# Attention output accumulation order, Q/state reload timing on the sync queue, and the layernorm statistics chain

A Trainium2 kernel in raw Bass, reviewed for correctness before it was run.

## The reference

~~~python
import numpy as np
import jax
import jax.numpy as jnp
def _softmax(x, axis=-1):
    return jax.nn.softmax(x, axis=axis)
def _gelu(x):
    return jax.nn.gelu(x, approximate=True)
def _silu(x):
    return jax.nn.silu(x)
def _sigmoid(x):
    return jax.nn.sigmoid(x)
def _layernorm(x, axis=-1, eps=1e-05):
    m = jnp.mean(x, axis=axis, keepdims=True)
    v = jnp.var(x, axis=axis, keepdims=True)
    return (x - m) / jnp.sqrt(v + eps)
def _scatter_add(tgt, idx, src, axis=0):
    return tgt.at[idx].add(src)
def _segment_sum(src, seg, n):
    return jax.ops.segment_sum(src, seg, n)
kernel_name = 'mk_macaron_d1_jaxref_r4_9fc58e'
def setup_inputs(seed: int=0):
    np.random.seed(seed)
    _w = jnp.asarray
    def _L0_attn_setup():
        import math
        import jax, jax.numpy as jnp
        import numpy as np
        N_HEAD = 16
        X_INT = -100.0
        Y_INT = 1.0
        POWER = 2
        DIVISOR = 1000.0
        def polymax(x):
            m = Y_INT / X_INT
            lin_cond = (x >= X_INT) & (x <= 0)
            x_lin = jnp.where(lin_cond, x, 0.0)
            lin = jnp.where(lin_cond, m * x_lin + Y_INT, 0.0)
            pos_cond = x > 0
            x_pos = jnp.where(pos_cond, x, 0.0)
            poly = jnp.where(pos_cond, x_pos ** POWER + Y_INT, 0.0)
            return (poly + lin) / DIVISOR
        key = jax.random.key(seed)
        k1, k2, k3 = jax.random.split(key, 3)
        B, T, C = (2, 512, 256)
        x = jax.random.normal(k1, (B, T, C), dtype=jnp.float32)
        W_attn = jax.random.normal(k2, (C, 3 * C), dtype=jnp.float32) * (1.0 / math.sqrt(C))
        W_proj = jax.random.normal(k3, (C, C), dtype=jnp.float32) * (1.0 / math.sqrt(C))
        return {'x': x, 'W_attn': W_attn, 'W_proj': W_proj}
    _L0_attn_in = _L0_attn_setup()
    def _L0_ffn_setup():
        import jax, jax.numpy as jnp
        import numpy as np
        key = jax.random.key(seed)
        k1, k2, k3, k4, k5 = jax.random.split(key, 5)
        d_in, d_out, r = (256, 256, 32)
        x = jax.random.normal(k1, (8, 2048, d_in), dtype=jnp.float32)
        W = jax.random.normal(k2, (d_out, d_in), dtype=jnp.float32) * (1.0 / np.sqrt(d_in))
        b = jax.random.normal(k3, (d_out,), dtype=jnp.float32) * 0.01
        V_r = jax.random.normal(k4, (d_in, r), dtype=jnp.float32) * (1.0 / np.sqrt(d_in))
        C = jax.random.normal(k5, (d_out, r), dtype=jnp.float32) * (1.0 / np.sqrt(r))
        return {'x': x, 'W': W, 'b': b, 'V_r': V_r, 'C': C}
    _L0_ffn_in = _L0_ffn_setup()
    _d = {'L0_attn_x': _L0_attn_in['x'], 'L0_attn_W_attn': _L0_attn_in['W_attn'], 'L0_attn_W_proj': _L0_attn_in['W_proj'], 'L0_ffn_W': _L0_ffn_in['W'], 'L0_ffn_b': _L0_ffn_in['b'], 'L0_ffn_V_r': _L0_ffn_in['V_r'], 'L0_ffn_C': _L0_ffn_in['C']}
    _x0 = _d['L0_attn_x']
    _d['L0_attn_x'] = jax.random.normal(jax.random.fold_in(jax.random.key(seed), 1), (4, 2048, 256), dtype=_x0.dtype)
    del _x0
    return _d
def reference(L0_attn_x, L0_attn_W_attn, L0_attn_W_proj, L0_ffn_W, L0_ffn_b, L0_ffn_V_r, L0_ffn_C):
    def _L0_attn_ref(x, W_attn, W_proj):
        import math
        import jax, jax.numpy as jnp
        import numpy as np
        N_HEAD = 16
        X_INT = -100.0
        Y_INT = 1.0
        POWER = 2
        DIVISOR = 1000.0
        def polymax(x):
            m = Y_INT / X_INT
            lin_cond = (x >= X_INT) & (x <= 0)
            x_lin = jnp.where(lin_cond, x, 0.0)
            lin = jnp.where(lin_cond, m * x_lin + Y_INT, 0.0)
            pos_cond = x > 0
            x_pos = jnp.where(pos_cond, x, 0.0)
            poly = jnp.where(pos_cond, x_pos ** POWER + Y_INT, 0.0)
            return (poly + lin) / DIVISOR
        B, T, C = x.shape
        H = N_HEAD
        hd = C // H
        qkv = x @ W_attn
        q, k, v = jnp.split(qkv, 3, axis=-1)
        q = q.reshape(B, T, H, hd).transpose(0, 2, 1, 3)
        k = k.reshape(B, T, H, hd).transpose(0, 2, 1, 3)
        v = v.reshape(B, T, H, hd).transpose(0, 2, 1, 3)
        att = jnp.einsum('bhid,bhjd->bhij', q, k) * (1.0 / math.sqrt(hd))
        causal = jnp.tril(jnp.ones((T, T), dtype=bool))
        att = jnp.where(causal[None, None], att, -jnp.inf)
        att = polymax(att)
        y = jnp.einsum('bhij,bhjd->bhid', att, v)
        y = y.transpose(0, 2, 1, 3).reshape(B, T, C)
        return y @ W_proj
    def _L0_ffn_ref(x, W, b, V_r, C):
        import jax, jax.numpy as jnp
        import numpy as np
        base = jnp.einsum('bsd,od->bso', x, W) + b
        correction = jnp.einsum('bsr,or->bso', jnp.einsum('bsd,dr->bsr', x, V_r), C)
        return base + correction
    x = L0_attn_x
    x = x + 0.5 * _L0_ffn_ref(_layernorm(x, axis=-1), L0_ffn_W, L0_ffn_b, L0_ffn_V_r, L0_ffn_C)
    x = x + _L0_attn_ref(_layernorm(x, axis=-1), L0_attn_W_attn, L0_attn_W_proj)
    x = x + 0.5 * _L0_ffn_ref(_layernorm(x, axis=-1), L0_ffn_W, L0_ffn_b, L0_ffn_V_r, L0_ffn_C)
    return x
_drawn_inputs = setup_inputs
def setup_inputs(seed=0):
    import zlib
    import numpy as np
    out = dict(_drawn_inputs(seed))
    spreads = {}
    factors = {'L0_ffn_b': 6.456}
    for name, (base, spread) in spreads.items():
        noise = np.random.default_rng([zlib.crc32(name.encode()), seed]).standard_normal(out[name].shape)
        drawn = base * np.exp(spread * noise) if base else spread * noise
        out[name] = jnp.asarray(drawn.astype(out[name].dtype))
    for name, factor in factors.items():
        out[name] = (out[name] * factor).astype(out[name].dtype)
    return out
~~~

## The kernel before

This version passed the check below.

Parts that the change does not touch are left out, as marked.

~~~python
from contextlib import ExitStack
from dataclasses import dataclass
import concourse.bass as bass
from concourse import mybir
F32 = mybir.dt.float32
BF16 = mybir.dt.bfloat16
ALU = mybir.AluOpType
ACT = mybir.ActivationFunctionType
AX = mybir.AxisListType
P = 128
BATCH, SEQ, DM = 4, 2048, 256
HEADS, HD = 16, 16
KC = DM // P
CH = 512
NB = CH // P
NCH = BATCH * SEQ // CH
CPB = SEQ // CH
QH = 4
QUADS = HEADS // QH
ITERS = BATCH * QUADS
RANK = 32
STRIP = 32
QD = QH * HD
QR = QD + 2
SPLITS = 3
PAIRS = [(0, 0), (0, 1), (0, 2), (1, 0), (1, 1), (2, 0)]
KROWS = len(PAIRS) * HD
EPS = 1e-5
SCALE = HD ** -0.5
X_INT = -100.0
SLOPE = 1.0 / X_INT
BOUND = 0.99 * -X_INT
DIVISOR = 1000.0
RISE = -SLOPE / 2
ONE = 1.0 - RISE * RISE
S_BUFS, RP_BUFS, L_BUFS = 2, 5, 5
LAG, SQUARE_LAG = 3, 1
TILES = []
# ... lines 39 to 42 left out
NT = len(TILES)
NHALF = 2 * NT
DIAG = [t for t, (c, kb, off) in enumerate(TILES) if kb >= NB * c]
FIRST = [min(t for t, x in enumerate(TILES) if x[0] == c) for c in range(CPB)]
LAST = [max(t for t, x in enumerate(TILES) if x[0] == c) for c in range(CPB)]
KEY_FIRST = [min(t for t, x in enumerate(TILES) if x[1] // NB == kc) for kc in range(CPB)]
KEY_LAST = [max(t for t, x in enumerate(TILES) if x[1] // NB == kc) for kc in range(CPB)]
OFF_DIAG = [t for t in range(NT) if t not in DIAG]
WHOLE = OFF_DIAG[3::4] + [t for t in DIAG if TILES[t][2] >= 2 * P]
def shared(T):
    return T % NT not in WHOLE
def act_raises(H):
    return shared(H // 2) and H % 2 == 1
def diag_index(T):
    return T // NT * len(DIAG) + DIAG.index(T % NT)
def diag_tile(D):
# ... lines 59 to 63 left out
PIECES = {"z1T": 1, "z2T": 1, "z3T": 1, "qT": 2, "k": 4, "kT": 1, "state": 1, "v": 4, "ffn": 4, "out": 4, "proj": 4}
EMPTIER = {"z1T": "act", "z2T": "act", "z3T": "act", "qT": "act", "k": "act", "kT": "act", "v": "act",
           "state": "dve", "ffn": "dve", "out": "dve", "proj": "dve"}
COUNT = {"z1T": 2, "z2T": 2, "z3T": 2, "qT": 2, "k": 2, "kT": 2, "state": NB, "v": 2, "ffn": 2, "out": 2, "proj": 2}
A_FULL = {"z1T": (32, 34), "ffn": (38, 42), "z2T": (61, 63), "ln1": 8, "ln2": 45}
B_FULL = {"qT": (0, 6), "k": (8, 12), "v": (16, 20), "kT": (46, 52), "state": (48, 54, 56, 58)}
C_FULL = {"proj": (24, 28), "ln3": 32, "z3T": (65, 67), "out": (71, 75)}
A_FIRST = {"z1T": (12, 13), "ffn": (14, 18), "z2T": (34, 35), "ln1": 0, "ln2": 22}
A_EARLY = {"z1T": (12, 13), "ffn": (16, 20), "z2T": (38, 39), "ln1": 0, "ln2": 24}
B_EARLY = {"qT": (0, 2), "k": (4, 8), "kT": (14, 15), "v": (24, 28), "state": (32, 33, 34, 35)}
C_HALF = {"proj": (0, 6), "ln3": 10, "z3T": (24, 26), "out": (28, 34)}
C_LATE = {"proj": (0, 4), "ln3": 8, "z3T": (20, 21), "out": (22, 26)}
C_SHORT = {"proj": (0, 4), "ln3": 8, "z3T": (20, 21), "out": (22, 26)}
HALVES_AFTER = 28
AGGR, SCALES, ROOT, NORM, BIAS = NB, NB + 3, NB + 4, NB + 4, 2 * NB + 4
@dataclass(eq=False)
class Job:
    kind: str
    chunk: int
    i: int
    start: int
    k: int = 0
    emptied: int = 0
    @property
# ... lines 88 to 92 left out
class Order:
    def __init__(self):
# ... lines 95 to 99 left out
        self.next_half = 0
    def stage(self, chunk, at, table):
        for kind, starts in table.items():
            if kind.startswith("ln"):
# ... lines 104 to 107 left out
    def put_halves(self, slots):
        for s in slots:
            assert s not in self.halves
            self.halves[s] = self.next_half
            self.next_half += 1
    def stretch(self, length, slots=()):
        self.put_halves([self.n + s for s in slots])
        at = self.n
# ... lines 116 to 134 left out
    def made(self, kind, chunk, i):
        return self.place[kind, chunk, i].k + 1
    def emptied(self, kind, chunk, i):
        x = self.place[kind, chunk, i]
        return x.who, x.emptied
def spread(first, last, n):
    return [first + (last - first) * i // n for i in range(n)]
def order():
    o = Order()
    at = o.stretch(36)
    o.stage(0, at, A_FIRST)
    starts = []
    for c, length in enumerate((40, 40, 40, 44, 48)):
        at = o.stretch(length)
        o.stage(c, at, B_EARLY)
        o.stage(c + 1, at, A_EARLY)
        starts.append(at + HALVES_AFTER)
    starts[CPB] = o.n
    for c in range(CPB):
        o.put_halves(spread(starts[c], starts[c + 1], 2 * (LAST[c] + 1 - FIRST[c])))
    for n in range(1, ITERS):
        at = o.stretch(NHALF, range(NHALF))
        if n + CPB < NCH:
            o.stage(n + CPB, at, B_FULL)
        if n + CPB + 1 < NCH:
            o.stage(n + CPB + 1, at, A_FULL)
        if CPB <= n < ITERS - CPB:
# ... lines 162 to 217 left out
ORDER = order()
EARLY = CPB + 1
def build(nc, x_in, w_attn, w_proj, ffn_w, ffn_b, ffn_v, ffn_c, out):
    ctx = ExitStack()
    with ctx:
        def sb(name, shape, dt=F32):
            return ctx.enter_context(nc.sbuf_tensor(name, shape, dt))
        def ps(name, shape, dt=F32):
            return ctx.enter_context(nc.psum_tensor(name, shape, dt))
        def sem(name):
            return ctx.enter_context(nc.semaphore(name))
# ... lines 229 to 231 left out
        x1_d = nc.dram_tensor("x1_scratch", [NCH * CH, DM], F32, kind="Internal").ap()
        part_d = nc.dram_tensor("part_scratch", [NCH, P, 2, KC, SPLITS, CH], BF16, kind="Internal").ap()
        qT_d = nc.dram_tensor("qT_scratch", [NCH, KC, P, CH], F32, kind="Internal").ap()
        v_d = nc.dram_tensor("v_scratch", [NCH, P, QUADS, NB, QD], F32, kind="Internal").ap()
        st_d = nc.dram_tensor("state_scratch", [BATCH, CPB * NB + 1, QR, HEADS * STRIP], F32, kind="Internal").ap()
        y_d = nc.dram_tensor("y_scratch", [DM, NCH * CH], F32, kind="Internal").ap()
        ident = sb("ident", [P, P])
        w_ffn = sb("w_ffn", [P, KC, DM])
        w_qkv = sb("w_qkv", [P, KC, 3 * DM])
        w_out = sb("w_out", [P, KC, DM])
        bias_half = sb("bias_half", [P, DM])
        smask = sb("smask", [QR, DM])
        slope_mask = sb("slope_mask", [P, 2, P])
        rise = sb("rise", [P, 1])
        qs = sb("qs", [KROWS, QH, SEQ], BF16)
        ks = sb("ks", [KROWS, QH, SEQ], BF16)
        vt = sb("vt", [P, SEQ // P, QD])
        qT = sb("qT", [QR, SEQ])
        st = sb("st", [QR, SEQ // P, QH * STRIP])
        rp = [sb(f"rp{i}", [P, QH, CH]) for i in range(RP_BUFS)]
        lin = [sb(f"lin{i}", [P, QH, P]) for i in range(L_BUFS)]
        x_sb = sb("x_sb", [P, NB, DM])
        x1 = sb("x1", [P, NB, DM])
        z = sb("z", [P, NB, DM])
# ... lines 256 to 267 left out
        x2 = [sb(f"x2_{i}", [P, NB, DM]) for i in range(2)]
        z3 = sb("z3", [P, NB, DM])
        z3T = zT
        w_in = z3[:, 0:KC, :]
        vr_in, c_in = [rp[0][:, i, 0:KC * RANK].rearrange("p (k r) -> p k r", k=KC) for i in range(2)]
        vrT, cT = [rp[1][0:RANK, i, 0:DM] for i in range(2)]
        LNS = ("ln1", "ln2", "ln3")
        bnst = {k: sb(f"bnst_{k}", [P, NB, 6]) for k in LNS}
        mv = {k: sb(f"mv_{k}", [P, NB, 2]) for k in LNS}
        var = {k: sb(f"var_{k}", [P, NB]) for k in LNS}
        sd = {k: sb(f"sd_{k}", [P, NB]) for k in LNS}
        rstd = {k: sb(f"rstd_{k}", [P, NB]) for k in LNS}
        shift = {k: sb(f"shift_{k}", [P, NB]) for k in LNS}
        qk_max = sb("qk_max", [P, NCH, 2 * KC])
        qk_top = sb("qk_top", [P, 2 * KC])
        qk_prod = sb("qk_prod", [P, KC])
        head_bound = sb("head_bound", [1, HEADS])
        bound = sb("bound", [1, 1])
        no_low = sb("no_low", [1, 1], mybir.dt.int32)
        score = [ps(f"score{i}", [P, 2, CH]) for i in range(S_BUFS)]
        y_ps = [ps(f"y_ps{i}", [P, CH]) for i in range(2)]
        bank = [ps(f"bank{i}", [P, CH]) for i in range(2)]
        ffn_loaded = sem("ffn_loaded")
        bias_loaded = sem("bias_loaded")
        qkv_loaded = sem("qkv_loaded")
        out_loaded = sem("out_loaded")
        ident_ready = sem("ident_ready")
        filled = sem("filled")
        first_q_stored = sem("first_q_stored")
        first_k_stored = sem("first_k_stored")
        const_ready = sem("const_ready")
        setup_pe = sem("setup_pe")
        setup_act = sem("setup_act")
        st_zero = sem("st_zero")
        job_done = sem("job_done")
        emptied = {"act": sem("emptied_act"), "dve": sem("emptied_dve")}
        x_loaded = sem("x_loaded")
        x1_stored = sem("x1_stored")
        v_stored = sem("v_stored")
        qT_stored = sem("qT_stored")
        parts_stored = sem("parts_stored")
        st_stored = sem("st_stored")
        c_loaded = sem("c_loaded")
        out_stored = sem("out_stored")
        xb_ready = sem("xb_ready")
        x2b_ready = sem("x2b_ready")
        stats_done = {k: sem(f"stats_{k}") for k in LNS}
        aggr_done = {k: sem(f"aggr_{k}") for k in LNS}
        var_done = {k: sem(f"var_done_{k}") for k in LNS}
        sd_done = {k: sem(f"sd_done_{k}") for k in LNS}
        rstd_done = {k: sem(f"rstd_done_{k}") for k in LNS}
        norm_ready = {k: sem(f"norm_ready_{k}") for k in LNS}
        z_ready = {k: sem(f"z_ready_{k}") for k in LNS}
        split_step = sem("split_step")
        st_added = sem("st_added")
        k_loaded = [sem(f"k_loaded{c}") for c in range(CPB)]
        q_loaded = [sem(f"q_loaded{c}") for c in range(CPB)]
        v_loaded = [sem(f"v_loaded{c}") for c in range(CPB)]
# ... lines 326 to 347 left out
        low_stored = sem("low_stored")
        waits_met = {e.engine: sem(f"waits_met_{i}") for i, e in enumerate((nc.gpsimd, nc.sync))}
        CONSTS, FILLED = 8, 4
        LOADS = len(PAIRS)
        BASE = 16
# ... lines 353 to 374 left out
        def split(eng, b, i, step):
            if step == 0:
                wait_emptied(eng, "qT" if i < KC else "kT", b, i % KC)
                if i == 0 and b > 0:
                    eng.wait_ge(parts_stored, b * 16)
# ... lines 380 to 390 left out
        SPLIT = (1, 6, 6)
# ... lines 392 to 400 left out
        def _(sp):
# ... lines 402 to 411 left out
            def load_k(n, kc, where):
# ... lines 413 to 415 left out
                for r, (_, k_part) in enumerate(PAIRS):
                    src = part_d[bass.ds(a, 1), bass.ds((g % 2) * QD, QD), 1, bass.ds(g // 2, 1), k_part, :]
                    sp.dma_start(ks[HD * r:HD * r + HD, :, cols],
                                 src.rearrange("o (u d) g t -> (o g d) u t", u=QH)).then_inc(where, 16)
            def load_v(n, kc, where):
                b, g = n // QUADS, n % QUADS
# ... lines 422 to 424 left out
            def load_q(n, c, where):
# ... lines 426 to 428 left out
                for r, (q_part, _) in enumerate(PAIRS):
                    src = part_d[bass.ds(a, 1), bass.ds((g % 2) * QD, QD), 0, bass.ds(g // 2, 1), q_part, :]
                    sp.dma_start(qs[HD * r:HD * r + HD, :, cols],
                                 src.rearrange("o (u d) g t -> (o g d) u t", u=QH)).then_inc(where, 16)
            def load_qT(n, c, where):
                b, g = n // QUADS, n % QUADS
# ... lines 435 to 449 left out
            def load_c(seq):
                c = seq % NCH
                b = c // CPB
                if seq < NCH:
                    last_window = (b * QUADS + QUADS - 1) * CPB + c % CPB
                    sp.wait_ge(y_stored[last_window % 2], (last_window // 2 + 1) * (16 * QH))
                    sp.wait_ge(x1_stored, (c + 1) * 16)
                if seq > 0:
# ... lines 458 to 460 left out
            def store_y(n, c):
                w = n * CPB + c
                sp.wait_ge(y_copied, w + 1)
                for h in range(QH):
                    sp.dma_start(y_d[(n % QUADS) * QD + h * HD:(n % QUADS) * QD + h * HD + HD,
                                     (n // QUADS) * SEQ + c * CH:(n // QUADS) * SEQ + c * CH + CH],
                                 y_sb[w % 2][STRIP * h:STRIP * h + HD, :]).then_inc(y_stored[w % 2], 16)
            at = {}
            def put(slot, what, *args):
                at.setdefault(slot, []).append((what, *args))
            for x in o.jobs:
# ... lines 472 to 491 left out
                    last_y = o.copy_slot[(x.chunk // CPB * QUADS + QUADS - 1) * CPB + x.chunk % CPB] if x.chunk < NCH else o.again
                    put(max(x.start - 12, last_y + 1), "c", x.chunk)
                if (x.kind, x.i) == ("out", 1):
                    put(x.empty_at + 1, "out", x.chunk)
            for n in range(ITERS):
                for c in range(CPB):
                    at.setdefault(o.copy_slot[n * CPB + c] + 1, []).insert(0, ("y", n, c))
                    if n + 1 < ITERS:
                        put(o.half_slot[2 * (n * NT + LAST[c]) + 1] + 2, "q", n + 1, c)
                        put(o.values_slot[n * NT + KEY_LAST[c]] + 1, "k", n + 1, c)
            def slot(s):
                for what, *args in at.get(s, ()):
                    if what == "x1":
                        a, = args
                        wait_emptied(sp, "ffn", a, 1)
                        if a + 1 < NCH:
                            sp.dma_start(x_sb[:], x_d[CH * (a + 1):CH * (a + 2), :].rearrange("(i p) d -> p i d", p=P)).then_inc(x_loaded, 16)
                        sp.dma_start(x1_d[CH * a:CH * a + CH, :].rearrange("(i p) d -> p i d", p=P), x1[:]).then_inc(x1_stored, 16)
                    if what == "qT":
                        b, = args
                        wait_emptied(sp, "qT", b, 1)
                        sp.dma_start(qT_d[b].rearrange("k p t -> p k t"), qkT[:, 0:KC, :]).then_inc(qT_stored, 16)
                    if what == "v":
# ... lines 515 to 531 left out
                    if what == "first q":
                        c, = args
                        cols = slice(CH * c, CH * c + CH)
                        if c == 0:
                            sp.wait_ge(filled, FILLED)
                        wait_emptied(sp, "qT", c, 0)
                        sp.dma_start(qT[1:QD + 1, cols], qkT[0:QD, 0, :]).then_inc(qT_loaded[c], 16)
                        sp.wait_ge(split_step, 12 * c + 3)
                        sp.dma_start(part_d[c, :, 0, 0], parts[:, 0, :, :]).then_inc(first_q_stored, 16)
# ... lines 541 to 552 left out
                    if what == "first st":
                        c, = args
                        sp.wait_ge(st_zero, 16 * BATCH)
                        sp.wait_ge(st_stored, (c + 1) * 16)
                        load_st(0, c, st_loaded[c])
                    if what == "q":
                        n, c = args
                        all_stored(n // QUADS * CPB + c + 1)
                        sp.wait_ge(qk_done, 2 * (2 * ((n - 1) * NT + LAST[c]) + 2))
                        sp.wait_ge(pv_done, (n - 1) * NT + FIRST[c] + 1)
                        load_q(n, c, q_loaded[c])
                        load_qT(n, c, qT_loaded[c])
                        load_st(n, c, st_loaded[c])
                    if what == "k":
                        n, c = args
                        sp.wait_ge(pv_done, (n - 1) * NT + KEY_LAST[c] + 1)
                        load_k(n, c, k_loaded[c])
                        load_v(n, c, v_loaded[c])
                    if what == "y":
                        store_y(*args)
                    if what == "c":
# ... lines 574 to 582 left out
            def correct(n):
# ... lines 584 to 589 left out
                for c in range(CPB):
# ... lines 591 to 595 left out
                    for dram, rows in strips:
                        sp.dma_start(dram, y_sb[1][rows, :]).then_inc(low_stored, 16)
                    wait_alone(sp, low_stored, (n * CPB + (c + 1)) * (16 * QH))
            lows(sp, correct, slot)
        @block.gpsimd
        def _(pool):
# ... lines 602 to 611 left out
            pool.affine_select(out=smask[:], in_=smask[:], compare_op=ALU.is_ge, fill=0.0, base=-1,
                               pattern=[[0, QUADS], [-HD, QH], [0, HD]], channel_multiplier=1).then_inc(const_ready, 1)
            pool.wait_ge(const_ready, 5)
            pool.affine_select(out=smask[:], in_=smask[:], compare_op=ALU.is_ge, fill=0.0, base=HD,
                               pattern=[[0, QUADS], [HD, QH], [0, HD]], channel_multiplier=-1).then_inc(const_ready, 1)
            by_parity = smask[:].rearrange("p (g e d) -> p g e d", g=KC, e=2)
            for odd in range(2):
# ... lines 619 to 622 left out
            pool.wait_ge(bias_loaded, 16)
            pool.tensor_scalar(bias_half[:], bias_half[:], 0.5, 0.0, ALU.mult, ALU.add).then_inc(bias_loaded, 1)
            pool.wait_ge(bias_loaded, 17)
            def normalise(k, src, dst, chunk, i):
# ... lines 627 to 636 left out
                if i == NB - 1:
                    ins.then_inc(z_ready[k], 1)
            def add_bias(k, x, ready, chunk, i):
                if i == 0:
                    pool.wait_ge(z_ready[k], chunk + 1)
                ins = pool.tensor_tensor(x[:, i, :], x[:, i, :], bias_half[:], ALU.add)
                if i == NB - 1:
# ... lines 644 to 648 left out
            def slot(s):
                H = o.halves.get(s)
                if H is not None and H % 2:
                    T = H // 2
# ... lines 653 to 678 left out
                for x in o.empties.get(s - 1, ()):
                    if x.kind == "state":
# ... lines 681 to 687 left out
                        if i == 0 and b % CPB == 0:
                            if b == 0:
                                pool.wait_ge(st_zero, 16 * BATCH)
                            pool.tensor_copy(heads[:, 0], add).then_inc(st_added, 1)
                        else:
                            pool.tensor_tensor(heads[:, i], heads[:, (i - 1) % NB], add, ALU.add).then_inc(st_added, 1)
            for s in range(o.again):
                slot(s)
# ... lines 696 to 705 left out
        def _(act):
# ... lines 707 to 709 left out
            def empty_weights():
                for k in range(KC):
                    act.wait_ge(setup_pe, 2 + k)
                    nc.scalar.activation(w_ffn[:, k, :], y_ps[k][:, 0:DM], ACT.Copy, scale=0.5).then_inc(setup_act, 1)
                act.wait_ge(const_ready, CONSTS)
                act.wait_ge(filled, FILLED)
            def empty(x):
# ... lines 717 to 732 left out
                if kind in ("qT", "kT"):
                    j = i if kind == "qT" else KC + i
                    if j == 0 and a > 0:
# ... lines 736 to 738 left out
                        if a <= CPB:
                            act.wait_ge(qT_loaded[a - 1], 16)
                            act.wait_ge(q_loaded[a - 1], 16 * LOADS)
                            act.wait_ge(k_loaded[a - 1], 16 * LOADS)
# ... lines 743 to 745 left out
            def copy_y(n, c):
                w = n * CPB + c
                act.wait_ge(pv_done, n * NT + LAST[c] + 1)
                if w >= 2:
                    act.wait_ge(y_stored[w % 2], (w // 2) * (16 * QH))
                nc.scalar.activation(y_sb[w % 2][:], y_ps[w % 2][:], ACT.Copy).then_inc(y_copied, 1)
            def slot(s):
                for x in o.empties.get(s, ()):
                    if x.who == "act":
                        empty(x)
                H = o.halves.get(s)
                if H is not None and act_raises(H):
                    T = H // 2
                    off = TILES[T % NT][2]
                    if T >= RP_BUFS:
                        act.wait_ge(pv_done, T - RP_BUFS + 1)
                    for v in range(2):
                        act.wait_ge(qk_done, 2 * H + v + 1)
                        nc.scalar.activation(rp[T % RP_BUFS][:, 2 + v, off:CH], score[H % S_BUFS][:, v, off:CH],
                                             ACT.Relu).then_inc(raised["act"], 1)
                        if is_diag(T):
                            D = diag_index(T)
                            if D >= L_BUFS:
                                act.wait_ge(pv_done, diag_tile(D - L_BUFS) + 1)
                            nc.scalar.activation(lin[D % L_BUFS][:, 2 + v, :], score[H % S_BUFS][:, v, off:off + P],
                                                 ACT.Copy, scale=SLOPE, bias=ONE).then_inc(lin_done["act"], 1)
                for T in o.squares.get(s, ()):
                    off = TILES[T % NT][2]
                    if is_diag(T):
                        act.wait_ge(masked, o.masked[T] + 1)
                    if shared(T):
                        wait_raised(act, 2 * T + 1)
                        part = rp[T % RP_BUFS][:, 2:4, off:CH]
                        nc.scalar.activation(part, part, ACT.Square, bias=rise[:]).then_inc(squared["act"], 1)
                    else:
                        wait_raised(act, 2 * T + 1)
                        whole = rp[T % RP_BUFS][:, :, off:CH]
                        nc.scalar.activation(whole, whole, ACT.Square).then_inc(squared["act"], 1)
                for b, i, step in split_at.get(s, ()):
                    if b >= EARLY and step == 1:
                        split(act, b, i, 1)
                for n, c in o.copies.get(s, ()):
                    copy_y(n, c)
                for k, chunk, step in o.steps.get(s, ()):
                    if step == ROOT:
                        act.wait_ge(var_done[k], chunk + 1)
                        nc.scalar.activation(sd[k][:], var[k][:], ACT.Sqrt).then_inc(sd_done[k], 1)
            for s in range(o.again):
                if s == o.place["z1T", 0, 0].empty_at:
                    empty_weights()
                slot(s)
            lows(act, lambda n: None, slot)
        @block.vector
        def _(dve):
            dve.sem_inc(low_added, BASE)
            nc.vector.memset(st_new[:], 0.0).then_inc(filled, 1)
            nc.vector.memset(k_sb[:], 1.0).then_inc(filled, 1)
            nc.vector.memset(qT[:], 1.0).then_inc(filled, 1)
            nc.vector.memset(y_sb[0][:], 0.0).then_inc(filled, 1)
            def aggregate(k, chunk):
                dve.wait_ge(stats_done[k], (chunk + 1) * NB)
                for i in range(NB):
                    nc.vector.bn_aggr(mv[k][:, i, :], bnst[k][:, i, :]).then_inc(aggr_done[k], 1)
                dve.wait_ge(aggr_done[k], (chunk + 1) * NB)
                nc.vector.tensor_scalar(var[k][:], mv[k][:, :, 1], EPS, None, ALU.add).then_inc(var_done[k], 1)
            def scales(k, chunk):
                dve.wait_ge(sd_done[k], chunk + 1)
                if chunk > 0:
                    dve.wait_ge(z_ready[k], chunk)
                nc.vector.reciprocal(rstd[k][:], sd[k][:]).then_inc(rstd_done[k], 1)
                dve.wait_ge(rstd_done[k], chunk + 1)
                nc.vector.scalar_tensor_tensor(shift[k][:], mv[k][:, :, 0], -1.0, rstd[k][:], ALU.mult, ALU.mult).then_inc(norm_ready[k], 1)
            def empty(x):
                kind, a, i, src = x.kind, x.chunk, x.i, bank[x.k % 2]
                done = emptied["dve"]
                two = src[:].rearrange("p (b d) -> p b d", b=2)
                dve.wait_ge(job_done, x.k + 1)
                if kind == "ffn":
                    if i == 0:
                        dve.wait_ge(xb_ready, a + 1)
                        if a > 0:
                            dve.wait_ge(x1_stored, a * 16)
                    nc.vector.tensor_tensor(x1[:, 2 * i:2 * i + 2, :], two, x_sb[:, 2 * i:2 * i + 2, :], ALU.add).then_inc(done, 1)
                if kind == "proj":
                    if i == 0:
# ... lines 831 to 833 left out
                    nc.vector.scalar_tensor_tensor(x2[a % 2][:, 2 * i:2 * i + 2, :], two, 1.0 / DIVISOR, x1c[:, 2 * i:2 * i + 2, :],
                                                   ALU.mult, ALU.add).then_inc(done, 1)
                if kind == "out":
                    if i == 0:
                        dve.wait_ge(x2b_ready, a + 1)
                    nc.vector.tensor_tensor(x2[a % 2][:, 2 * i:2 * i + 2, :], two, x2[a % 2][:, 2 * i:2 * i + 2, :], ALU.add).then_inc(done, 1)
                if kind == "state":
                    if a * NB + i >= 2:
                        dve.wait_ge(st_added, a * NB + i - 1)
                    nc.vector.tensor_tensor(st_add[i % 2][:], src[0:QR, 0:DM], smask[:], ALU.mult).then_inc(done, 1)
            def slot(s):
                for x in o.empties.get(s, ()):
                    if x.who == "dve":
                        empty(x)
                H = o.halves.get(s)
                if H is not None and not act_raises(H):
                    T, u = H // 2, H % 2
                    off = TILES[T % NT][2]
                    if u == 0 and T >= RP_BUFS:
                        dve.wait_ge(pv_done, T - RP_BUFS + 1)
                    for v in range(2):
                        dve.wait_ge(qk_done, 2 * H + v + 1)
                        nc.vector.tensor_scalar(rp[T % RP_BUFS][:, 2 * u + v, off:CH], score[H % S_BUFS][:, v, off:CH],
                                                0.0, RISE, ALU.max, ALU.add).then_inc(raised["dve"], 1)
                        if is_diag(T):
                            D = diag_index(T)
                            if u == 0 and D >= L_BUFS:
                                dve.wait_ge(pv_done, diag_tile(D - L_BUFS) + 1)
                            nc.vector.scalar_tensor_tensor(lin[D % L_BUFS][:, 2 * u + v, :], score[H % S_BUFS][:, v, off:off + P],
                                                           ONE / SLOPE, slope_mask[:, 0, :], ALU.add, ALU.mult).then_inc(lin_done["dve"], 1)
                for x in o.empties.get(s - 1, ()):
                    if x.kind in ("qT", "kT"):
# ... lines 866 to 872 left out
                for k, chunk, step in o.steps.get(s, ()):
# ... lines 874 to 879 left out
                    if 0 <= step < NB:
                        nc.vector.bn_stats(bnst[k][:, step, :], x[:, step, :]).then_inc(stats_done[k], 1)
                    if step == AGGR:
                        aggregate(k, chunk)
# ... lines 884 to 889 left out
            dve.wait_ge(bounded, NCH * 2 * KC)
            nc.vector.tensor_reduce(qk_top[:], qk_max[:].rearrange("p c g -> p g c"), AX.X, ALU.max).then_inc(bound_ready, 1)
            dve.wait_ge(bound_ready, 1)
            nc.vector.tensor_tensor(qk_prod[:], qk_top[:, 0:KC], qk_top[:, KC:2 * KC], ALU.mult).then_inc(bound_step, 1)
            dve.wait_ge(bound_transposed, 1)
            nc.vector.tensor_reduce(head_bound[:], bank[0][0:1, 0:DM].rearrange("p (h d) -> p h d", h=HEADS), AX.X, ALU.add).then_inc(bound_ready, 1)
            dve.wait_ge(bound_ready, 2)
            nc.vector.tensor_reduce(bound[:], head_bound[:], AX.X, ALU.max).then_inc(bound_ready, 1)
            dve.wait_ge(bound_ready, 3)
            nc.vector.tensor_scalar(no_low[:], bound[:], BOUND, None, ALU.is_lt).then_inc(bound_ready, 1)
            def correct(n):
                for h in range(NHALF):
# ... lines 902 to 904 left out
                    dve.wait_ge(low_scored, n * NHALF + (h + 1))
                    nc.vector.tensor_scalar(line, sc, -SLOPE, -1.0, ALU.mult, ALU.add).then_inc(low_line, 1)
                    dve.wait_ge(low_line, n * NHALF + (h + 1))
                    nc.vector.scalar_tensor_tensor(rp[1][:, 0:2, off:CH], sc, X_INT, line,
                                                   ALU.is_lt, ALU.mult).then_inc(low_ready, 1)
                    if h == 2 * LAST[c] + 1:
                        dve.wait_ge(low_summed, n * CPB + (c + 1))
                        dve.wait_ge(low_y_loaded, (n * CPB + (c + 1)) * (16 * QH))
                        nc.vector.tensor_tensor(y_sb[1][:], y_ps[0][:], y_sb[0][:], ALU.add).then_inc(low_added, 1)
            lows(dve, correct, slot)
        @block.tensor
        def _(pe):
            def mm(*args, start=True, stop=True):
                return nc.tensor.matmul(*args, start=start, stop=stop, skip_group_check=True)
            def strips(dst, w, src, start=True, stop=True):
                for j in range(0, w.shape[-1], STRIP):
                    part = slice(j, min(j + STRIP, w.shape[-1]))
                    ins = mm(dst[part], w[:, part], src, start=start, stop=stop)
                return ins
            pe.wait_ge(ident_ready, 2)
            pe.wait_ge(ffn_loaded, 16 * 3)
            for k in range(KC):
                nc.tensor.transpose(score[0][0:32, 0, P * k:P * k + P], vr_in[:, k, :], ident[:])
                ins = nc.tensor.transpose(score[0][0:32, 0, DM + P * k:DM + P * k + P], c_in[:, k, :], ident[:])
            ins.then_inc(setup_pe, 1)
            pe.wait_ge(setup_act, 2)
            for k in range(KC):
                for j in range(KC):
                    dst = y_ps[k][:, P * j:P * j + P]
                    mm(dst, w_in[:, j, P * k:P * k + P], ident[:], start=True, stop=False)
                    ins = mm(dst, vrT[:, P * k:P * k + P], cT[:, P * j:P * j + P], start=False, stop=True)
                ins.then_inc(setup_pe, 1)
            def transposes(dst, src, i):
                for blk in range(NB):
                    ins = nc.tensor.transpose(dst[:, P * blk:P * blk + P], src[:, blk, P * i:P * i + P], ident[:])
                return ins
            def job(x, piece):
# ... lines 942 to 948 left out
                if kind in ("z1T", "z2T", "z3T"):
                    name = {"z1T": "ln1", "z2T": "ln2", "z3T": "ln3"}[kind]
                    if first:
                        pe.wait_ge(z_ready[name], a + 1)
                    ins = transposes(dst, z3 if kind == "z3T" else z, i)
                if kind in ("ffn", "out", "proj", "v", "k"):
# ... lines 955 to 1000 left out
                                 qs[:, head, CH * c + off:CH * c + CH])
                    ins.then_inc(qk_done, 1)
            def values(T):
                n, t = T // NT, T % NT
                c, kb, off = TILES[t]
                w = n * CPB + c
                y = y_ps[w % 2]
                if t == KEY_FIRST[kb // NB]:
                    pe.wait_ge(v_loaded[kb // NB], (n + 1) * 16)
                if t == FIRST[c]:
                    pe.wait_ge(qT_loaded[c], (n + 1) * 16)
                    pe.wait_ge(st_loaded[c], (n + 1) * 16)
                    if w >= 2:
                        pe.wait_ge(y_copied, w - 1)
                    for m in range(NB):
                        strips(y[:, P * m:P * m + P], st[:, NB * c + m, :], qT[:, CH * c + P * m:CH * c + P * m + P],
                               start=m == 0, stop=False)
                if t in DIAG:
                    wait_lin(pe, 2 * T)
                    wait_lin(pe, 2 * T + 1)
                    if shared(T):
                        pe.wait_ge(masked, o.masked[T] + 2)
                for who, value in o.squared[T].items():
                    if value:
                        pe.wait_ge(squared[who], value)
                for head in range(QH):
                    ins = mm(y[STRIP * head:STRIP * head + HD, off:CH], vt[:, kb, HD * head:HD * head + HD],
                             rp[T % RP_BUFS][:, head, off:CH], start=False, stop=t == LAST[c])
                if t in DIAG:
                    for head in range(QH):
                        ins = mm(y[STRIP * head:STRIP * head + HD, off:off + P], vt[:, kb, HD * head:HD * head + HD],
                                 lin[diag_index(T) % L_BUFS][:, head, :], start=False, stop=t == LAST[c])
                ins.then_inc(pv_done, 1)
            def slot(s):
                if s in o.halves:
                    score_half(o.halves[s])
                if s in o.values:
                    values(o.values[s])
                for x, piece in o.pieces.get(s, ()):
                    job(x, piece)
            for s in range(o.again):
                slot(s)
            pe.wait_ge(bound_step, 1)
            for who in ("act", "dve"):
                pe.wait_ge(emptied[who], sum(x.who == who and x.chunk < NCH for x in o.jobs))
            for g in range(KC):
                ins = nc.tensor.transpose(bank[0][0:1, P * g:P * g + P], qk_prod[:, g:g + 1], ident[:])
# ... lines 1048 to 1070 left out
_INS = ['L0_attn_x', 'L0_attn_W_attn', 'L0_attn_W_proj', 'L0_ffn_W', 'L0_ffn_b', 'L0_ffn_V_r', 'L0_ffn_C']
_OUTS = [((BATCH, SEQ, DM), 'float32')]
def kernel(**inputs):
# ... lines 1074 to 1079 left out
    for name in _INS:
        a = _np.ascontiguousarray(inputs[name])
        arrays[f"in_{name}_dram"] = a
        args.append(nc.dram_tensor(f"in_{name}_dram", a.shape, _mybir.dt.from_np(a.dtype), kind="ExternalInput").ap())
    for i, (shape, dtype) in enumerate(_OUTS):
        dt = _mybir.dt.from_np(_np.dtype(dtype))
        args.append(nc.dram_tensor(f"out_{i}_dram", shape, dt, kind="ExternalOutput").ap())
# ... lines 1087 to 1090 left out
~~~

## The change

The value products of a query chunk now open the PSUM group of `y_ps`, and the linear state product closes it at the chunk's last tile, on 16-row head slices instead of 32-row strips. The tensor engine therefore needs `qT` and `st` only late, so their reload moves to a new "st" slot, while the `qs` reload no longer waits for value work. In the layernorm, the epsilon add is folded into the Sqrt as a per-partition bias, which removes one vector instruction and its semaphore from each chunk, and the step offsets are re-spaced. The early schedule constants become tables with the same numbers.

~~~diff
--- before.py
+++ after.py
@@ -73,10 +73,11 @@
 B_EARLY = {"qT": (0, 2), "k": (4, 8), "kT": (14, 15), "v": (24, 28), "state": (32, 33, 34, 35)}
 C_HALF = {"proj": (0, 6), "ln3": 10, "z3T": (24, 26), "out": (28, 34)}
 C_LATE = {"proj": (0, 4), "ln3": 8, "z3T": (20, 21), "out": (22, 26)}
 C_SHORT = {"proj": (0, 4), "ln3": 8, "z3T": (20, 21), "out": (22, 26)}
-HALVES_AFTER = 28
-AGGR, SCALES, ROOT, NORM, BIAS = NB, NB + 3, NB + 4, NB + 4, 2 * NB + 4
+HALVES_AFTER = (28, 28, 28, 28)
+LENGTHS = (36, 40, 40, 40, 44, 48)
+AGGR, SCALES, ROOT, NORM, BIAS = NB, NB + 4, NB + 2, NB + 5, 2 * NB + 5
 @dataclass(eq=False)
 class Job:
     kind: str
     chunk: int
@@ -140,17 +141,18 @@
 def spread(first, last, n):
     return [first + (last - first) * i // n for i in range(n)]
 def order():
     o = Order()
-    at = o.stretch(36)
+    at = o.stretch(LENGTHS[0])
     o.stage(0, at, A_FIRST)
     starts = []
-    for c, length in enumerate((40, 40, 40, 44, 48)):
+    for c, length in enumerate(LENGTHS[1:]):
         at = o.stretch(length)
         o.stage(c, at, B_EARLY)
         o.stage(c + 1, at, A_EARLY)
-        starts.append(at + HALVES_AFTER)
-    starts[CPB] = o.n
+        if c < CPB:
+            starts.append(at + HALVES_AFTER[c])
+    starts.append(o.n)
     for c in range(CPB):
         o.put_halves(spread(starts[c], starts[c + 1], 2 * (LAST[c] + 1 - FIRST[c])))
     for n in range(1, ITERS):
         at = o.stretch(NHALF, range(NHALF))
@@ -242,8 +244,9 @@
         bias_half = sb("bias_half", [P, DM])
         smask = sb("smask", [QR, DM])
         slope_mask = sb("slope_mask", [P, 2, P])
         rise = sb("rise", [P, 1])
+        eps = sb("eps", [P, 1])
         qs = sb("qs", [KROWS, QH, SEQ], BF16)
         ks = sb("ks", [KROWS, QH, SEQ], BF16)
         vt = sb("vt", [P, SEQ // P, QD])
         qT = sb("qT", [QR, SEQ])
@@ -273,9 +276,8 @@
         vrT, cT = [rp[1][0:RANK, i, 0:DM] for i in range(2)]
         LNS = ("ln1", "ln2", "ln3")
         bnst = {k: sb(f"bnst_{k}", [P, NB, 6]) for k in LNS}
         mv = {k: sb(f"mv_{k}", [P, NB, 2]) for k in LNS}
-        var = {k: sb(f"var_{k}", [P, NB]) for k in LNS}
         sd = {k: sb(f"sd_{k}", [P, NB]) for k in LNS}
         rstd = {k: sb(f"rstd_{k}", [P, NB]) for k in LNS}
         shift = {k: sb(f"shift_{k}", [P, NB]) for k in LNS}
         qk_max = sb("qk_max", [P, NCH, 2 * KC])
@@ -292,8 +294,9 @@
         qkv_loaded = sem("qkv_loaded")
         out_loaded = sem("out_loaded")
         ident_ready = sem("ident_ready")
         filled = sem("filled")
+        y_cleared = sem("y_cleared")
         first_q_stored = sem("first_q_stored")
         first_k_stored = sem("first_k_stored")
         const_ready = sem("const_ready")
         setup_pe = sem("setup_pe")
@@ -312,9 +315,8 @@
         xb_ready = sem("xb_ready")
         x2b_ready = sem("x2b_ready")
         stats_done = {k: sem(f"stats_{k}") for k in LNS}
         aggr_done = {k: sem(f"aggr_{k}") for k in LNS}
-        var_done = {k: sem(f"var_done_{k}") for k in LNS}
         sd_done = {k: sem(f"sd_done_{k}") for k in LNS}
         rstd_done = {k: sem(f"rstd_done_{k}") for k in LNS}
         norm_ready = {k: sem(f"norm_ready_{k}") for k in LNS}
         z_ready = {k: sem(f"z_ready_{k}") for k in LNS}
@@ -497,8 +499,9 @@
                 for c in range(CPB):
                     at.setdefault(o.copy_slot[n * CPB + c] + 1, []).insert(0, ("y", n, c))
                     if n + 1 < ITERS:
                         put(o.half_slot[2 * (n * NT + LAST[c]) + 1] + 2, "q", n + 1, c)
+                        put(o.values_slot[n * NT + LAST[c]] + 1, "st", n + 1, c)
                         put(o.values_slot[n * NT + KEY_LAST[c]] + 1, "k", n + 1, c)
             def slot(s):
                 for what, *args in at.get(s, ()):
                     if what == "x1":
@@ -558,10 +561,12 @@
                     if what == "q":
                         n, c = args
                         all_stored(n // QUADS * CPB + c + 1)
                         sp.wait_ge(qk_done, 2 * (2 * ((n - 1) * NT + LAST[c]) + 2))
-                        sp.wait_ge(pv_done, (n - 1) * NT + FIRST[c] + 1)
                         load_q(n, c, q_loaded[c])
+                    if what == "st":
+                        n, c = args
+                        sp.wait_ge(pv_done, (n - 1) * NT + LAST[c] + 1)
                         load_qT(n, c, qT_loaded[c])
                         load_st(n, c, st_loaded[c])
                     if what == "k":
                         n, c = args
@@ -787,32 +792,33 @@
                 for n, c in o.copies.get(s, ()):
                     copy_y(n, c)
                 for k, chunk, step in o.steps.get(s, ()):
                     if step == ROOT:
-                        act.wait_ge(var_done[k], chunk + 1)
-                        nc.scalar.activation(sd[k][:], var[k][:], ACT.Sqrt).then_inc(sd_done[k], 1)
+                        act.wait_ge(aggr_done[k], (chunk + 1) * NB)
+                        nc.scalar.activation(sd[k][:], mv[k][:, :, 1], ACT.Sqrt, bias=eps[:]).then_inc(sd_done[k], 1)
             for s in range(o.again):
                 if s == o.place["z1T", 0, 0].empty_at:
                     empty_weights()
                 slot(s)
             lows(act, lambda n: None, slot)
         @block.vector
         def _(dve):
             dve.sem_inc(low_added, BASE)
+            nc.vector.memset(eps[:], EPS)
+            for k in range(KC):
+                nc.vector.memset(y_ps[k][:], 0.0).then_inc(y_cleared, 1)
             nc.vector.memset(st_new[:], 0.0).then_inc(filled, 1)
             nc.vector.memset(k_sb[:], 1.0).then_inc(filled, 1)
             nc.vector.memset(qT[:], 1.0).then_inc(filled, 1)
             nc.vector.memset(y_sb[0][:], 0.0).then_inc(filled, 1)
             def aggregate(k, chunk):
                 dve.wait_ge(stats_done[k], (chunk + 1) * NB)
+                if chunk > 0:
+                    dve.wait_ge(z_ready[k], chunk)
                 for i in range(NB):
                     nc.vector.bn_aggr(mv[k][:, i, :], bnst[k][:, i, :]).then_inc(aggr_done[k], 1)
-                dve.wait_ge(aggr_done[k], (chunk + 1) * NB)
-                nc.vector.tensor_scalar(var[k][:], mv[k][:, :, 1], EPS, None, ALU.add).then_inc(var_done[k], 1)
             def scales(k, chunk):
                 dve.wait_ge(sd_done[k], chunk + 1)
-                if chunk > 0:
-                    dve.wait_ge(z_ready[k], chunk)
                 nc.vector.reciprocal(rstd[k][:], sd[k][:]).then_inc(rstd_done[k], 1)
                 dve.wait_ge(rstd_done[k], chunk + 1)
                 nc.vector.scalar_tensor_tensor(shift[k][:], mv[k][:, :, 0], -1.0, rstd[k][:], ALU.mult, ALU.mult).then_inc(norm_ready[k], 1)
             def empty(x):
@@ -927,8 +933,9 @@
                 nc.tensor.transpose(score[0][0:32, 0, P * k:P * k + P], vr_in[:, k, :], ident[:])
                 ins = nc.tensor.transpose(score[0][0:32, 0, DM + P * k:DM + P * k + P], c_in[:, k, :], ident[:])
             ins.then_inc(setup_pe, 1)
             pe.wait_ge(setup_act, 2)
+            pe.wait_ge(y_cleared, KC)
             for k in range(KC):
                 for j in range(KC):
                     dst = y_ps[k][:, P * j:P * j + P]
                     mm(dst, w_in[:, j, P * k:P * k + P], ident[:], start=True, stop=False)
@@ -1006,16 +1013,10 @@
                 w = n * CPB + c
                 y = y_ps[w % 2]
                 if t == KEY_FIRST[kb // NB]:
                     pe.wait_ge(v_loaded[kb // NB], (n + 1) * 16)
-                if t == FIRST[c]:
-                    pe.wait_ge(qT_loaded[c], (n + 1) * 16)
-                    pe.wait_ge(st_loaded[c], (n + 1) * 16)
-                    if w >= 2:
-                        pe.wait_ge(y_copied, w - 1)
-                    for m in range(NB):
-                        strips(y[:, P * m:P * m + P], st[:, NB * c + m, :], qT[:, CH * c + P * m:CH * c + P * m + P],
-                               start=m == 0, stop=False)
+                if t == FIRST[c] and w >= 2:
+                    pe.wait_ge(y_copied, w - 1)
                 if t in DIAG:
                     wait_lin(pe, 2 * T)
                     wait_lin(pe, 2 * T + 1)
                     if shared(T):
@@ -1024,13 +1025,21 @@
                     if value:
                         pe.wait_ge(squared[who], value)
                 for head in range(QH):
                     ins = mm(y[STRIP * head:STRIP * head + HD, off:CH], vt[:, kb, HD * head:HD * head + HD],
-                             rp[T % RP_BUFS][:, head, off:CH], start=False, stop=t == LAST[c])
+                             rp[T % RP_BUFS][:, head, off:CH], start=t == FIRST[c], stop=False)
                 if t in DIAG:
                     for head in range(QH):
                         ins = mm(y[STRIP * head:STRIP * head + HD, off:off + P], vt[:, kb, HD * head:HD * head + HD],
-                                 lin[diag_index(T) % L_BUFS][:, head, :], start=False, stop=t == LAST[c])
+                                 lin[diag_index(T) % L_BUFS][:, head, :], start=False, stop=False)
+                if t == LAST[c]:
+                    pe.wait_ge(qT_loaded[c], (n + 1) * 16)
+                    pe.wait_ge(st_loaded[c], (n + 1) * 16)
+                    for m in range(NB):
+                        for head in range(QH):
+                            ins = mm(y[STRIP * head:STRIP * head + HD, P * m:P * m + P],
+                                     st[:, NB * c + m, STRIP * head:STRIP * head + HD],
+                                     qT[:, CH * c + P * m:CH * c + P * m + P], start=False, stop=m == NB - 1)
                 ins.then_inc(pv_done, 1)
             def slot(s):
                 if s in o.halves:
                     score_half(o.halves[s])
~~~

## The check

The check is the build for the chip, then a run in the instruction-level simulator with its race detector on. The run must end, and the outputs must be finite and agree with the reference within bounds. The ways it can end:

A. it passes
B. a data race: two accesses to the same memory (SBUF, PSUM or DRAM) that nothing orders, a PSUM bank conflict among them
C. a semaphore race: a wait that different increments can meet, or an increment or clear that is not ordered with a wait and can change what the wait sees
D. deadlock or hang: instructions wait on each other for ever, whether the build finds the cycle, the simulator stops, or the run times out
E. NaN or inf turns up in an output or on the way
F. wrong values: finite, but they differ from the reference by more than the check allows
G. a read of memory that was never written or still holds another tile's data, or an access out of bounds
H. the build refuses the kernel: no space, an operand or instruction that the hardware rules do not allow, or a check of the builder such as low-precision accumulation
I. the chip stops the program with an error

## The review, before the run

**PSUM group in `y_ps`.** The opener is now the value matmul with `start=t == FIRST[c]`, one per head at partitions 0, 32, 64 and 96. By the Trainium skill's PSUM page, a start clears bits for one bank in the written quadrants only, so head 1 does not clear head 0. The old `start=m==0` strips already relied on this.

Every later write of the chunk uses `start=False` on the same 16 rows. If the first tile had `off > 0`, the unwritten columns would have clear bits and be overwritten by their first product, so the sum is right in any tile order. `pv_done` hangs on the final `ins`, which at `LAST[c]` is the last state matmul.

**Padding rows 16–31 of each strip.** The old strips wrote them; now no value or state matmul does, yet `copy_y` reads all of `y_ps[w % 2][:]`. The memsets fill both banks, and the weight setup then overwrites columns 0–255 with finite numbers. Order: two increments of `y_cleared`, then `pe.wait_ge(y_cleared, KC)` with KC = 2, then PE order and `pv_done` to ACT. A start clears bits, not data. `store_y` takes only `STRIP * h:STRIP * h + HD`, so the leftovers never leave the chip.

**Bank reuse.** `t == FIRST[c] and w >= 2` still waits for `y_copied` at `w - 1`, which covers the copy of window w-2.

**`qT` and `st` reload.** The reader is now the last tile. The "st" slot waits for `pv_done` at `(n - 1) * NT + LAST[c] + 1`, which includes that read. PE waits for `(n + 1) * 16`, and only one load per semaphore is in flight.

The DRAM side needs `all_stored`, which stays in "q". "q" sits at the second half's slot + 2 and "st" at the values slot + 1. Values follow the scores, and on a tie "q" is put first, so SP reaches `all_stored` first.

**`qs` reload.** Its only constraint on overwriting the buffer is the score reads: `2 * (2 * ((n - 1) * NT + LAST[c]) + 2)` is four increments per tile through `LAST[c]`. Dropping the `pv_done` wait is safe.

**Deadlock.** SP blocks on a value tile one slot earlier, the pattern "k" already uses. PE needs the reloaded data about NHALF slots later. For n = 0 the state is needed later than before. ROOT at step 6 now precedes SCALES at 8; formerly it followed SCALES. NORM covers 9–12 and BIAS 13–16. `z1T` at 12 or later and the bias consumers can at most wait briefly for Pool.

**Layernorm buffers.** `mv` is now read by ACT too. The next `aggregate` waits for `z_ready[k]` at `chunk`, reached through normalise, scales and `sd_done`, so that read is over. The same wait, earlier in DVE order, still protects `rstd` and `shift`. `sd` is overwritten only after `aggr_done` of the new chunk, which follows the old reciprocal. DVE no longer waits for its own `aggr_done`, but `scales` reads `mv` after `sd_done`, and ACT had waited for `(chunk + 1) * NB`.

**`eps`.** This is the place that deserves the least trust: `memset(eps[:], EPS)` has no increment. ACT reads it after `aggr_done`, carried by much later DVE instructions. Completion within an engine is in order, and the passing code relies on that where only the last normalise increments `z_ready`.

**Shapes and numerics.** The state operand is [66, 16] by [66, 128] into 16 rows at a legal quadrant start. `mv[k][:, :, 1]` and `sd` are both [P, NB], and the bias is fp32 [P, 1]. sqrt(var + eps) is the same formula, and only the fp32 summation order changes.

**Schedule tables.** Lengths 36, 40, 40, 40, 44, 48 and four offsets of 28 give the old `starts`, with `o.n` appended as the fifth. Three `var_done` semaphores go and one arrives.

Chances: A 88, B 4, C 1, D 2, E 1, F 2, G 1, H 1, I 0.
Forecast: A.

## The result

The version passed the check.

## An earlier try

An earlier version of this change failed with a semaphore race:

~~~text
SemaphoreRace: PE (I-19796) waits for semaphore $162 st_loaded0 >= 16, which can be met by SP (I-103) (incremented it to 16) and also by SP (I-144) (incremented it to 32): on hardware the wait may pass after either.
~~~

From that version to this one:

~~~diff
--- before.py
+++ after.py
@@ -494,18 +494,19 @@
                     last_y = o.copy_slot[(x.chunk // CPB * QUADS + QUADS - 1) * CPB + x.chunk % CPB] if x.chunk < NCH else o.again
                     put(max(x.start - 12, last_y + 1), "c", x.chunk)
                 if (x.kind, x.i) == ("out", 1):
                     put(x.empty_at + 1, "out", x.chunk)
             for n in range(ITERS):
                 for c in range(CPB):
                     at.setdefault(o.copy_slot[n * CPB + c] + 1, []).insert(0, ("y", n, c))
                     if n + 1 < ITERS:
                         put(o.half_slot[2 * (n * NT + LAST[c]) + 1] + 2, "q", n + 1, c)
+                        put(o.values_slot[n * NT + LAST[c]] + 1, "st", n + 1, c)
                         put(o.values_slot[n * NT + KEY_LAST[c]] + 1, "k", n + 1, c)
             def slot(s):
                 for what, *args in at.get(s, ()):
                     if what == "x1":
                         a, = args
                         wait_emptied(sp, "ffn", a, 1)
                         if a + 1 < NCH:
                             sp.dma_start(x_sb[:], x_d[CH * (a + 1):CH * (a + 2), :].rearrange("(i p) d -> p i d", p=P)).then_inc(x_loaded, 16)
                         sp.dma_start(x1_d[CH * a:CH * a + CH, :].rearrange("(i p) d -> p i d", p=P), x1[:]).then_inc(x1_stored, 16)
@@ -555,20 +556,22 @@
                     if what == "first st":
                         c, = args
                         sp.wait_ge(st_zero, 16 * BATCH)
                         sp.wait_ge(st_stored, (c + 1) * 16)
                         load_st(0, c, st_loaded[c])
                     if what == "q":
                         n, c = args
                         all_stored(n // QUADS * CPB + c + 1)
                         sp.wait_ge(qk_done, 2 * (2 * ((n - 1) * NT + LAST[c]) + 2))
-                        sp.wait_ge(pv_done, (n - 1) * NT + FIRST[c] + 1)
                         load_q(n, c, q_loaded[c])
+                    if what == "st":
+                        n, c = args
+                        sp.wait_ge(pv_done, (n - 1) * NT + LAST[c] + 1)
                         load_qT(n, c, qT_loaded[c])
                         load_st(n, c, st_loaded[c])
                     if what == "k":
                         n, c = args
                         sp.wait_ge(pv_done, (n - 1) * NT + KEY_LAST[c] + 1)
                         load_k(n, c, k_loaded[c])
                         load_v(n, c, v_loaded[c])
                     if what == "y":
                         store_y(*args)
~~~

## Which parts matter

Each of these was run through the same check:

- the change without its part at lines 1010 to 1032 (from `if t == FIRST[c]:`) of the kernel before: passed the check

## Why

**Reload of `st` and `qT`.** This is the place an earlier try decides. In that try the reload sat in the "q" slot behind `sp.wait_ge(pv_done, (n - 1) * NT + FIRST[c] + 1)` and a wait for the scores. The tensor engine's wait `pe.wait_ge(st_loaded[c], (n + 1) * 16)` had already moved to the chunk's last value tile.

The finished first tile and the finished scores do not show that the last value tile has passed its wait. For `c` = 0 the load for `n` = 0 raises `st_loaded0` to 16 and the load for `n` = 1 raises it to 32. The wait for 16 could be met by either, which is what the race message says. The same gap left `st` open to being overwritten before its read; no run reported that separately.

This version loads both tensors in the "st" slot after `sp.wait_ge(pv_done, (n - 1) * NT + LAST[c] + 1)`. `ins.then_inc(pv_done, 1)` comes after the state loop, so at the last tile it sits on the last state matmul. That matmul follows the two waits in tensor-engine order. The next load therefore follows both the passed wait and the finished read, which closes the semaphore race and the buffer reuse together.

**Which half needs which.** With the hunk at lines 1010 to 1032 left out, the state product again opens the group, while the reload stays late. That version passed. The check thus accepts the late reload with an early reader, and the earlier try shows that a late reader is not safe with the early reload.

**`qs`.** Its reload lost the `pv_done` wait. The wait on `qk_done`, `2 * (2 * ((n - 1) * NT + LAST[c]) + 2)`, covers four score increments per tile through the last one. In the printed code only the score matmuls read `qs`; some lines are left out, and the pass is the evidence that nothing more was needed.

**PSUM group.** `start=t == FIRST[c]` opens the group once in each head's quadrant, since heads start at rows 0, 32, 64 and 96. Everything later uses `start=False` on the same 16 rows. A start on the state product would have discarded the value sums; this slip was not run.

**Padding rows.** The value and state matmuls no longer write rows 16 to 31 of a strip, but `copy_y` reads the whole of `y_ps[w % 2][:]`. The two memsets give those rows finite contents, and `pe.wait_ge(y_cleared, KC)` with `KC` = 2 orders them before the weight setup. Without them the copy would read never-written columns; not run.

**Layernorm chain.** The scalar engine waits for all `NB` increments of `aggr_done`, then reads `mv[k][:, :, 1]`. The vector engine reads `mv` again in `scales` only after `sd_done`, so its own earlier writes are covered through the scalar engine. `eps` carries no increment; it is the vector engine's first memset, and the scalar engine reads it after `aggr_done` from much later vector instructions. The detector accepted this.

**Not settled.** No run isolates the need for `y_cleared` or for moving the `z_ready` wait into `aggregate`. The slot arithmetic that puts "q" before "st" depends on lines left out; the pass is the evidence that it holds. No run shown says whether the change is faster.

## On a chip

The pass leaves open whether `eps` has landed when the scalar engine first reads it, since its memset has no increment and only later vector instructions signal. The Trainium skill's VectorE page warns that same-engine order alone does not make a dependent read safe, and reports that one intervening vector operation removed the stale read in its cases, but it measures no case with another engine as reader and many instructions between. For this case, therefore, nothing shown settles the chip's behaviour.

## The review in hindsight

The forecast was right. The deciding step was "The reader is now the last tile. The "st" slot waits for `pv_done` at `(n - 1) * NT + LAST[c] + 1`, which includes that read." That is the wait in which the failing earlier try differed: it loaded both tensors in the "q" slot after a wait for `FIRST[c]`. The review also tied the increment to the final state matmul ("at `LAST[c]` is the last state matmul"), without which the wait would prove nothing about the read.

It kept the `qs` reload apart from the `st` and `qT` reload and gave each its own last reader, which is the split made between the earlier try and this version.

One support is weaker than it looks. For `eps` the review says that completion within an engine is in order and points to `normalise`, where only the last instruction increments `z_ready`. That code runs on the Pool engine, while the `eps` memset runs on the vector engine, so the example does not carry over by itself. The place was rightly named the least trusted, and the run raised no objection to it.

## What to carry to other kernels

When a change moves a buffer's read later, find the reload of that buffer and check that it waits for an increment placed after the new read; a wait that covered the old place may now come too early. Check the counting semaphore as well: the next load's increment must not be able to meet a wait for the present load in place of the present load's own increment. If one slot reloads several buffers, derive the wait for each from its own last reader.
